# Order of the TensorEngine work inside one pipeline trip of the softmax-free attention block (`block_b`)

A Trainium2 kernel in raw Bass, reviewed for correctness before it was run.

## The reference

~~~python
import numpy as np
import jax
import jax.numpy as jnp
def _softmax(x, axis=-1):
    return jax.nn.softmax(x, axis=axis)
def _gelu(x):
    return jax.nn.gelu(x, approximate=True)
def _silu(x):
    return jax.nn.silu(x)
def _sigmoid(x):
    return jax.nn.sigmoid(x)
def _layernorm(x, axis=-1, eps=1e-05):
    m = jnp.mean(x, axis=axis, keepdims=True)
    v = jnp.var(x, axis=axis, keepdims=True)
    return (x - m) / jnp.sqrt(v + eps)
def _scatter_add(tgt, idx, src, axis=0):
    return tgt.at[idx].add(src)
def _segment_sum(src, seg, n):
    return jax.ops.segment_sum(src, seg, n)
kernel_name = 'mk_hybrid_d1_jaxref_r8_8e816c'
def setup_inputs(seed: int=0):
    np.random.seed(seed)
    _w = jnp.asarray
    def _L0_attn_a_setup():
        import jax, jax.numpy as jnp
        import numpy as np
        D_MODEL = 128
        N_HEADS = 16
        HEAD_DIM = D_MODEL // N_HEADS
        EPS_ATTN = 1e-06
        EPS_LN = 1e-05
        def layer_norm(x, gamma, beta):
            mu = jnp.mean(x, axis=-1, keepdims=True)
            var = jnp.var(x, axis=-1, keepdims=True)
            return (x - mu) * jax.lax.rsqrt(var + EPS_LN) * gamma + beta
        def linear_attention(x, Wq, bq, Wk, bk, Wv, bv, Wo, bo):
            N, L, _ = x.shape
            H, Dh = (N_HEADS, HEAD_DIM)
            Q = (x @ Wq + bq).reshape(N, L, H, Dh)
            K = (x @ Wk + bk).reshape(N, L, H, Dh)
            V = (x @ Wv + bv).reshape(N, L, H, Dh)
            Q = jax.nn.elu(Q) + 1.0
            K = jax.nn.elu(K) + 1.0
            KV = jnp.einsum('nshd,nshm->nhmd', K, V)
            Ksum = K.sum(axis=1)
            Z = 1.0 / (jnp.einsum('nlhd,nhd->nlh', Q, Ksum) + EPS_ATTN)
            out = jnp.einsum('nlhd,nhmd,nlh->nlhm', Q, KV, Z)
            out = out.reshape(N, L, H * Dh)
            return out @ Wo + bo
        key = jax.random.key(seed)
        ks = jax.random.split(key, 16)
        s = 1.0 / np.sqrt(D_MODEL)
        inp = {'x': jax.random.normal(ks[0], (4, 512, D_MODEL), dtype=jnp.float32), 'Wq': jax.random.normal(ks[1], (D_MODEL, D_MODEL), dtype=jnp.float32) * s, 'bq': jnp.zeros((D_MODEL,), jnp.float32), 'Wk': jax.random.normal(ks[2], (D_MODEL, D_MODEL), dtype=jnp.float32) * s, 'bk': jnp.zeros((D_MODEL,), jnp.float32), 'Wv': jax.random.normal(ks[3], (D_MODEL, D_MODEL), dtype=jnp.float32) * s, 'bv': jnp.zeros((D_MODEL,), jnp.float32), 'Wo': jax.random.normal(ks[4], (D_MODEL, D_MODEL), dtype=jnp.float32) * s, 'bo': jnp.zeros((D_MODEL,), jnp.float32), 'W1': jax.random.normal(ks[5], (D_MODEL, 4 * D_MODEL), dtype=jnp.float32) * s, 'b1': jnp.zeros((4 * D_MODEL,), jnp.float32), 'W2': jax.random.normal(ks[6], (4 * D_MODEL, D_MODEL), dtype=jnp.float32) * (0.5 * s), 'b2': jnp.zeros((D_MODEL,), jnp.float32), 'g1': jnp.ones((D_MODEL,), jnp.float32), 'beta1': jnp.zeros((D_MODEL,), jnp.float32), 'g2': jnp.ones((D_MODEL,), jnp.float32), 'beta2': jnp.zeros((D_MODEL,), jnp.float32)}
        return inp
    _L0_attn_a_in = _L0_attn_a_setup()
    def _L0_attn_b_setup():
        import math
        import jax, jax.numpy as jnp
        import numpy as np
        B, L, D_MODEL = (2, 256, 128)
        N_HEAD, HEAD_DIM = (16, 64)
        ATT_SCALE = 1.0
        key = jax.random.key(seed)
        ks = jax.random.split(key, 6)
        HD = N_HEAD * HEAD_DIM
        def xavier(k, fan_in, fan_out):
            lim = math.sqrt(6.0 / (fan_in + fan_out))
            return jax.random.uniform(k, (fan_in, fan_out), jnp.float32, -lim, lim)
        return {'x': jax.random.normal(ks[0], (B, L, D_MODEL), jnp.float32), 'Wq': xavier(ks[1], D_MODEL, HD), 'bq': jnp.zeros((HD,), jnp.float32), 'Wk': xavier(ks[2], D_MODEL, HD), 'bk': jnp.zeros((HD,), jnp.float32), 'Wv': xavier(ks[3], D_MODEL, HD), 'bv': jnp.zeros((HD,), jnp.float32), 'Wo': xavier(ks[4], HD, D_MODEL), 'bo': jax.random.uniform(ks[5], (D_MODEL,), jnp.float32, -1.0 / math.sqrt(HD), 1.0 / math.sqrt(HD))}
    _L0_attn_b_in = _L0_attn_b_setup()
    def _L0_ffn_setup():
        import jax, jax.numpy as jnp
        import numpy as np
        D = 128
        H = 4
        DF = 512
        E = 8
        EPS = 1e-05
        def _layer_norm(x, g, b):
            mu = jnp.mean(x, axis=-1, keepdims=True)
            var = jnp.mean(jnp.square(x - mu), axis=-1, keepdims=True)
            return (x - mu) * jax.lax.rsqrt(var + EPS) * g + b
        def _mha(x, Wqkv, bqkv, Wo, bo):
            S, B, _ = x.shape
            hd = D // H
            qkv = x @ Wqkv.T + bqkv
            q, k, v = jnp.split(qkv, 3, axis=-1)
            to_heads = lambda t: t.reshape(S, B, H, hd).transpose(1, 2, 0, 3)
            q, k, v = (to_heads(q), to_heads(k), to_heads(v))
            scores = jnp.einsum('bhqd,bhkd->bhqk', q, k) * (1.0 / np.sqrt(hd))
            att = jax.nn.softmax(scores, axis=-1)
            o = jnp.einsum('bhqk,bhkd->bhqd', att, v)
            o = o.transpose(2, 0, 1, 3).reshape(S, B, D)
            return o @ Wo.T + bo
        def _moe(x, Wg, W1, b1, W2, b2):
            S, B, _ = x.shape
            xf = x.reshape(S * B, D)
            logits = xf @ Wg.T
            idx = jnp.argmax(logits, axis=-1)
            out = jnp.zeros_like(xf)
            for e in range(E):
                m = (idx == e)[:, None].astype(xf.dtype)
                h = jax.nn.relu(xf @ W1[e] + b1[e])
                out = out + m * (h @ W2[e] + b2[e])
            return out.reshape(S, B, D)
        key = jax.random.key(seed)
        ks = jax.random.split(key, 16)
        S, B = (64, 8)
        s = lambda k, shape, fan: jax.random.normal(k, shape, jnp.float32) * (1.0 / np.sqrt(fan))
        return {'x': jax.random.normal(ks[0], (S, B, D), jnp.float32), 'Wqkv': s(ks[1], (3 * D, D), D), 'bqkv': jnp.zeros((3 * D,), jnp.float32), 'Wo': s(ks[2], (D, D), D), 'bo': jnp.zeros((D,), jnp.float32), 'g1': jnp.ones((D,), jnp.float32), 'be1': jnp.zeros((D,), jnp.float32), 'g2': jnp.ones((D,), jnp.float32), 'be2': jnp.zeros((D,), jnp.float32), 'Wg': s(ks[3], (E, D), D), 'W1': s(ks[4], (E, D, DF), D), 'b1': jnp.zeros((E, DF), jnp.float32), 'W2': s(ks[5], (E, DF, D), DF), 'b2': jnp.zeros((E, D), jnp.float32)}
    _L0_ffn_in = _L0_ffn_setup()
    _d = {'L0_attn_a_x': _L0_attn_a_in['x'], 'L0_attn_a_Wq': _L0_attn_a_in['Wq'], 'L0_attn_a_bq': _L0_attn_a_in['bq'], 'L0_attn_a_Wk': _L0_attn_a_in['Wk'], 'L0_attn_a_bk': _L0_attn_a_in['bk'], 'L0_attn_a_Wv': _L0_attn_a_in['Wv'], 'L0_attn_a_bv': _L0_attn_a_in['bv'], 'L0_attn_a_Wo': _L0_attn_a_in['Wo'], 'L0_attn_a_bo': _L0_attn_a_in['bo'], 'L0_attn_a_W1': _L0_attn_a_in['W1'], 'L0_attn_a_b1': _L0_attn_a_in['b1'], 'L0_attn_a_W2': _L0_attn_a_in['W2'], 'L0_attn_a_b2': _L0_attn_a_in['b2'], 'L0_attn_a_g1': _L0_attn_a_in['g1'], 'L0_attn_a_beta1': _L0_attn_a_in['beta1'], 'L0_attn_a_g2': _L0_attn_a_in['g2'], 'L0_attn_a_beta2': _L0_attn_a_in['beta2'], 'L0_attn_b_Wq': _L0_attn_b_in['Wq'], 'L0_attn_b_bq': _L0_attn_b_in['bq'], 'L0_attn_b_Wk': _L0_attn_b_in['Wk'], 'L0_attn_b_bk': _L0_attn_b_in['bk'], 'L0_attn_b_Wv': _L0_attn_b_in['Wv'], 'L0_attn_b_bv': _L0_attn_b_in['bv'], 'L0_attn_b_Wo': _L0_attn_b_in['Wo'], 'L0_attn_b_bo': _L0_attn_b_in['bo'], 'L0_ffn_Wqkv': _L0_ffn_in['Wqkv'], 'L0_ffn_bqkv': _L0_ffn_in['bqkv'], 'L0_ffn_Wo': _L0_ffn_in['Wo'], 'L0_ffn_bo': _L0_ffn_in['bo'], 'L0_ffn_g1': _L0_ffn_in['g1'], 'L0_ffn_be1': _L0_ffn_in['be1'], 'L0_ffn_g2': _L0_ffn_in['g2'], 'L0_ffn_be2': _L0_ffn_in['be2'], 'L0_ffn_Wg': _L0_ffn_in['Wg'], 'L0_ffn_W1': _L0_ffn_in['W1'], 'L0_ffn_b1': _L0_ffn_in['b1'], 'L0_ffn_W2': _L0_ffn_in['W2'], 'L0_ffn_b2': _L0_ffn_in['b2']}
    _x0 = _d['L0_attn_a_x']
    _d['L0_attn_a_x'] = jax.random.normal(jax.random.fold_in(jax.random.key(seed), 1), (16, 256, 128), dtype=_x0.dtype)
    del _x0
    return _d
def reference(L0_attn_a_x, L0_attn_a_Wq, L0_attn_a_bq, L0_attn_a_Wk, L0_attn_a_bk, L0_attn_a_Wv, L0_attn_a_bv, L0_attn_a_Wo, L0_attn_a_bo, L0_attn_a_W1, L0_attn_a_b1, L0_attn_a_W2, L0_attn_a_b2, L0_attn_a_g1, L0_attn_a_beta1, L0_attn_a_g2, L0_attn_a_beta2, L0_attn_b_Wq, L0_attn_b_bq, L0_attn_b_Wk, L0_attn_b_bk, L0_attn_b_Wv, L0_attn_b_bv, L0_attn_b_Wo, L0_attn_b_bo, L0_ffn_Wqkv, L0_ffn_bqkv, L0_ffn_Wo, L0_ffn_bo, L0_ffn_g1, L0_ffn_be1, L0_ffn_g2, L0_ffn_be2, L0_ffn_Wg, L0_ffn_W1, L0_ffn_b1, L0_ffn_W2, L0_ffn_b2):
    def _L0_attn_a_ref(x, Wq, bq, Wk, bk, Wv, bv, Wo, bo, W1, b1, W2, b2, g1, beta1, g2, beta2):
        import jax, jax.numpy as jnp
        import numpy as np
        D_MODEL = 128
        N_HEADS = 16
        HEAD_DIM = D_MODEL // N_HEADS
        EPS_ATTN = 1e-06
        EPS_LN = 1e-05
        def layer_norm(x, gamma, beta):
            mu = jnp.mean(x, axis=-1, keepdims=True)
            var = jnp.var(x, axis=-1, keepdims=True)
            return (x - mu) * jax.lax.rsqrt(var + EPS_LN) * gamma + beta
        def linear_attention(x, Wq, bq, Wk, bk, Wv, bv, Wo, bo):
            N, L, _ = x.shape
            H, Dh = (N_HEADS, HEAD_DIM)
            Q = (x @ Wq + bq).reshape(N, L, H, Dh)
            K = (x @ Wk + bk).reshape(N, L, H, Dh)
            V = (x @ Wv + bv).reshape(N, L, H, Dh)
            Q = jax.nn.elu(Q) + 1.0
            K = jax.nn.elu(K) + 1.0
            KV = jnp.einsum('nshd,nshm->nhmd', K, V)
            Ksum = K.sum(axis=1)
            Z = 1.0 / (jnp.einsum('nlhd,nhd->nlh', Q, Ksum) + EPS_ATTN)
            out = jnp.einsum('nlhd,nhmd,nlh->nlhm', Q, KV, Z)
            out = out.reshape(N, L, H * Dh)
            return out @ Wo + bo
        x = x + linear_attention(x, Wq, bq, Wk, bk, Wv, bv, Wo, bo)
        x = layer_norm(x, g1, beta1)
        y = jax.nn.relu(x @ W1 + b1) @ W2 + b2
        return layer_norm(x + y, g2, beta2)
    def _L0_attn_b_ref(x, Wq, bq, Wk, bk, Wv, bv, Wo, bo):
        import math
        import jax, jax.numpy as jnp
        import numpy as np
        B, L, D_MODEL = (2, 256, 128)
        N_HEAD, HEAD_DIM = (16, 64)
        ATT_SCALE = 1.0
        b, l, _ = x.shape
        q = (x @ Wq + bq).reshape(b, l, N_HEAD, HEAD_DIM)
        k = (x @ Wk + bk).reshape(b, l, N_HEAD, HEAD_DIM)
        v = (x @ Wv + bv).reshape(b, l, N_HEAD, HEAD_DIM)
        scale = 1.0 / math.sqrt(HEAD_DIM ** ATT_SCALE)
        scores = jnp.einsum('blhd,bmhd->bhlm', q, k) * scale
        attn = jnp.einsum('bhlm,bmhd->blhd', scores, v)
        out = attn.reshape(b, l, N_HEAD * HEAD_DIM) @ Wo + bo
        return out
    def _L0_ffn_ref(x, Wqkv, bqkv, Wo, bo, g1, be1, g2, be2, Wg, W1, b1, W2, b2):
        import jax, jax.numpy as jnp
        import numpy as np
        D = 128
        H = 4
        DF = 512
        E = 8
        EPS = 1e-05
        def _layer_norm(x, g, b):
            mu = jnp.mean(x, axis=-1, keepdims=True)
            var = jnp.mean(jnp.square(x - mu), axis=-1, keepdims=True)
            return (x - mu) * jax.lax.rsqrt(var + EPS) * g + b
        def _mha(x, Wqkv, bqkv, Wo, bo):
            S, B, _ = x.shape
            hd = D // H
            qkv = x @ Wqkv.T + bqkv
            q, k, v = jnp.split(qkv, 3, axis=-1)
            to_heads = lambda t: t.reshape(S, B, H, hd).transpose(1, 2, 0, 3)
            q, k, v = (to_heads(q), to_heads(k), to_heads(v))
            scores = jnp.einsum('bhqd,bhkd->bhqk', q, k) * (1.0 / np.sqrt(hd))
            att = jax.nn.softmax(scores, axis=-1)
            o = jnp.einsum('bhqk,bhkd->bhqd', att, v)
            o = o.transpose(2, 0, 1, 3).reshape(S, B, D)
            return o @ Wo.T + bo
        def _moe(x, Wg, W1, b1, W2, b2):
            S, B, _ = x.shape
            xf = x.reshape(S * B, D)
            logits = xf @ Wg.T
            idx = jnp.argmax(logits, axis=-1)
            out = jnp.zeros_like(xf)
            for e in range(E):
                m = (idx == e)[:, None].astype(xf.dtype)
                h = jax.nn.relu(xf @ W1[e] + b1[e])
                out = out + m * (h @ W2[e] + b2[e])
            return out.reshape(S, B, D)
        y = _layer_norm(x + _mha(x, Wqkv, bqkv, Wo, bo), g1, be1)
        z = _layer_norm(y + _moe(y, Wg, W1, b1, W2, b2), g2, be2)
        return z
    x = L0_attn_a_x
    x = x + _L0_attn_a_ref(_layernorm(x, axis=-1), L0_attn_a_Wq, L0_attn_a_bq, L0_attn_a_Wk, L0_attn_a_bk, L0_attn_a_Wv, L0_attn_a_bv, L0_attn_a_Wo, L0_attn_a_bo, L0_attn_a_W1, L0_attn_a_b1, L0_attn_a_W2, L0_attn_a_b2, L0_attn_a_g1, L0_attn_a_beta1, L0_attn_a_g2, L0_attn_a_beta2)
    x = x + _L0_ffn_ref(_layernorm(x, axis=-1), L0_ffn_Wqkv, L0_ffn_bqkv, L0_ffn_Wo, L0_ffn_bo, L0_ffn_g1, L0_ffn_be1, L0_ffn_g2, L0_ffn_be2, L0_ffn_Wg, L0_ffn_W1, L0_ffn_b1, L0_ffn_W2, L0_ffn_b2)
    x = x + _L0_attn_b_ref(_layernorm(x, axis=-1), L0_attn_b_Wq, L0_attn_b_bq, L0_attn_b_Wk, L0_attn_b_bk, L0_attn_b_Wv, L0_attn_b_bv, L0_attn_b_Wo, L0_attn_b_bo)
    x = x + _L0_ffn_ref(_layernorm(x, axis=-1), L0_ffn_Wqkv, L0_ffn_bqkv, L0_ffn_Wo, L0_ffn_bo, L0_ffn_g1, L0_ffn_be1, L0_ffn_g2, L0_ffn_be2, L0_ffn_Wg, L0_ffn_W1, L0_ffn_b1, L0_ffn_W2, L0_ffn_b2)
    return x
_drawn_inputs = setup_inputs
def setup_inputs(seed=0):
    import zlib
    import numpy as np
    out = dict(_drawn_inputs(seed))
    spreads = {'L0_attn_a_bq': (0.0, 2.0),
     'L0_attn_a_bk': (0.0, 2.0),
     'L0_attn_a_bv': (0.0, 0.1),
     'L0_attn_a_bo': (0.0, 0.1),
     'L0_attn_a_b1': (0.0, 0.1),
     'L0_attn_a_b2': (0.0, 0.1),
     'L0_attn_a_g1': (1.0, 0.2),
     'L0_attn_a_beta1': (0.0, 0.1),
     'L0_attn_a_g2': (1.0, 0.2),
     'L0_attn_a_beta2': (0.0, 0.1),
     'L0_attn_b_bq': (0.0, 0.1),
     'L0_attn_b_bk': (0.0, 0.1),
     'L0_attn_b_bv': (0.0, 0.1),
     'L0_ffn_bqkv': (0.0, 0.1),
     'L0_ffn_bo': (0.0, 0.1),
     'L0_ffn_g1': (1.0, 0.2),
     'L0_ffn_be1': (0.0, 0.1),
     'L0_ffn_g2': (1.0, 0.2),
     'L0_ffn_be2': (0.0, 0.1),
     'L0_ffn_b1': (0.0, 0.1),
     'L0_ffn_b2': (0.0, 0.1)}
    factors = {'L0_attn_b_bo': 8.0}
    for name, (base, spread) in spreads.items():
        noise = np.random.default_rng([zlib.crc32(name.encode()), seed]).standard_normal(out[name].shape)
        drawn = base * np.exp(spread * noise) if base else spread * noise
        out[name] = jnp.asarray(drawn.astype(out[name].dtype))
    for name, factor in factors.items():
        out[name] = (out[name] * factor).astype(out[name].dtype)
    return out
~~~

## The kernel before

This version passed the check below.

Parts that the change does not touch are left out, as marked.

~~~python
from contextlib import ExitStack, contextmanager
import numpy as np
import concourse.bass as bass
from concourse import mybir
F32 = mybir.dt.float32
I32 = mybir.dt.int32
U32 = mybir.dt.uint32
ALU = mybir.AluOpType
ACT = mybir.ActivationFunctionType
AX = mybir.AxisListType
P = 128
D = 128
S, B = 16, 256
T = S * B
NT = T // P
PAIRS = NT // 2
HA = 16
HM, DM = 4, 32
HB, DB = 16, 64
F = 512
FC = F // P
E = 8
ET = (T + E * (P - 1)) // P
EW = F + F + D
ZS = 9
ROOM = T + 2 * P
PAY = 2 * D + 1
HAT = 0.125
ROW = 1.0 / (D * HAT)
EPS = 1e-5
FAR = -1e30
# ... lines 32 to 47 left out
def build(nc, A, out):
    ctx = ExitStack()
    with ctx:
        def sb(name, shape, dt=F32):
            return ctx.enter_context(nc.sbuf_tensor(name, shape, dt))
        def sem(name):
            return ctx.enter_context(nc.semaphore(name))
        bank = [ctx.enter_context(nc.psum_tensor(f"bank{b}", [P, 512], F32)) for b in range(4)]
        wide = ctx.enter_context(nc.psum_tensor("wide", [P, 2048], F32))
        bank += [wide[:, 512 * b:512 * (b + 1)] for b in range(4)]
        x1_dram = nc.dram_tensor("x1_dram", [T, D], F32)
        x2_dram = nc.dram_tensor("x2_dram", [T, D], F32)
        x3_dram = nc.dram_tensor("x3_dram", [T, D], F32)
        sorted_dram = [nc.dram_tensor(f"sorted{n}_dram", [P + E * ROOM, PAY], F32) for n in range(2)]
# ... lines 62 to 109 left out
        z0 = sb("z0", [P, 3, 2, D])
        z1 = sb("z1", [P, 3, 2, D])
        zt = sb("zt", [P, 3, 2, 2 * P])
        q_t = sb("q_t", [P, 3, 2 * P])
# ... lines 114 to 140 left out
        mv = sb("mv", [P, 3, 2])
        gram = sb("gram", [P, 3, P])
        m_sb = sb("m_sb", [P, 3, D])
        early = sb("early", [P, 6144])
        late = sb("late", [P, 6144])
# ... lines 146 to 231 left out
        X_PARTS = ((0, 2), (2, 8), (8, 16), (16, 24), (24, 32))
# ... lines 233 to 299 left out
        HAT_BANK = (4, 5)
# ... lines 301 to 307 left out
        N_A = len(hats_a)
# ... lines 309 to 321 left out
        N_T = N_A + len(hats_f) + len(hats_b)
# ... lines 323 to 332 left out
        N_HATS = N_A + len(hats_f) + len(hats_b)
# ... lines 334 to 392 left out
        a_s = {n: sem("a_" + n) for n in (
            "stats0", "stats1", "stats2", "step", "step1", "rstd", "rstd1", "z0", "z1", "turned", "zt", "kv_rows", "q_cols",
            "exp_q", "v", "phi", "sums", "masked", "att", "den", "inv", "att_t", "wo", "hid_a", "hid_b",
            "relu_a", "relu_b", "w2", "xres", "tmp", "x1")}
        a_stored = [sem(f"a_stored{n}") for n in range(2)]
        A_DEPTH, A_FIRST = 7, 8
        TT, QM, KV, ND, WO, W2B = bank[0], bank[1], bank[2], bank[3], bank[6], bank[7]
        WH = wide[:, 0:1024]
        @on("tensor")
        def _(pe):
# ... lines 403 to 405 left out
            def body(i, s, has, lap):
                c, l = s % 2, (s - 1) % 2
                if has(3):
                    pe.wait_ge(g["att_t"], i - 2)
                    after(pe, g["z1"], i - 3)
                    for t in range(2):
                        cut = slice(t * P, (t + 1) * P)
# ... lines 413 to 415 left out
                if has(1) or has(4):
# ... lines 417 to 421 left out
                    if has(4):
                        pe.wait_ge(g["z1"], i - 3)
                        for t in range(2):
                            last = nc.tensor.transpose(TT[:, 256 + t * P:256 + (t + 1) * P], z1[:, l, t, :], ident[:, :])
                    last.then_inc(g["turned"], 1)
                if has(2):
# ... lines 428 to 500 left out
        def _(dve):
            g = a_s
            def body(i, s, has, lap):
# ... lines 504 to 555 left out
                if has(3):
                    dve.wait_ge(g["rstd1"], i - 2)
                    for t in range(2):
                        last = normalise(z1[:, c, t, :], WO[:, t * P:(t + 1) * P], c, 4 + t)
                    last.then_inc(g["z1"], 1)
                if has(4):
                    dve.wait_ge(g["hid_b"], i - 3)
# ... lines 563 to 601 left out
        G_PARTS = ((0, 2), (2, 12), (12, 22), (22, 32))
        m_s = {k: sem("m_" + k) for k in (
            "stats0", "stats1", "step", "rstd", "z0", "z1", "turned", "zt", "qk", "kx", "v_rows", "v", "s",
            "masked", "max", "centred", "exp", "sum", "inv", "prob", "p_t", "att", "att_t", "wo", "gate", "gate_read",
            "best", "seen", "ranked", "first", "gone0", "hot", "rank", "placed", "pos", "pay_z", "pay_x", "pay_t")}
# ... lines 607 to 609 left out
        LAST = (PAIRS - 1) % 3
        M_BODIES = PAIRS + 4
        def attention_block(n, src_dram, stored_before):
            o, ob = n * PAIRS, n * M_BODIES
            DEPTH, FIRST = 8, 7
            TT, QK, VB, SB, WO, AV, GB, RB = (bank[k] for k in range(8))
# ... lines 616 to 625 left out
            def _(pe):
                g = m_s
                def body(i, s, has, lap):
# ... lines 629 to 639 left out
                    if has(4):
                        pe.wait_ge(g["att_t"], o + i - 3)
                        after(pe, g["z1"], o + i - 4)
                        for t in range(2):
                            cut = slice(t * P, (t + 1) * P)
# ... lines 645 to 647 left out
                    if has(1) or has(5):
# ... lines 649 to 653 left out
                        if has(5):
                            pe.wait_ge(g["z1"], o + i - 4)
                            for t in range(2):
                                last = nc.tensor.transpose(TT[:, 256 + t * P:256 + (t + 1) * P], z1[:, c2, t, :],
                                                           ident[:, :])
                        last.then_inc(g["turned"], 1)
# ... lines 660 to 701 left out
            def _(act):
                g = m_s
                def body(i, s, has, lap):
# ... lines 705 to 730 left out
                    if has(6):
                        after(act, sorted_[s % 3], lap(6) * 32 + laps(s % 3))
                        nc.scalar.activation(pay[:, s % 3, :, 0:D], z1[:, s % 3, :, :], ACT.Copy).then_inc(g["pay_z"], 1)
                pipeline(act, PAIRS, DEPTH - 1, 3, body, FIRST)
            @on("vector")
            def _(dve):
                g = m_s
                def body(i, s, has, lap):
# ... lines 739 to 820 left out
                    if has(4):
                        after(dve, g["pay_z"], o + i - 6)
                        for t in range(2):
                            last = nc.vector.tensor_scalar(z1[:, (s - 4) % 3, t, :], WO[:, t * P:(t + 1) * P],
                                                           mean[:, c, 0, 2 + t:3 + t], rstd[:, c, 2 + t:3 + t],
                                                           ALU.subtract, ALU.mult)
                        last.then_inc(g["z1"], 1)
                    if has(0):
                        for t in range(2):
# ... lines 830 to 868 left out
        R_STEPS = 14
        REPEAT = 16
# ... lines 871 to 888 left out
                link(nc.vector.tensor_tensor(ends_m[:, :, :], upto[:, :, :], n_tiles[:, :].unsqueeze(1).to_broadcast([P, E, E]),
                                             ALU.mult))
                link(nc.vector.tensor_reduce(out=ends[:, :], in_=ends_m[:, :, :], axis=AX.X, op=ALU.add))
                link(nc.vector.tensor_scalar(beyond[:, :], tile_no[:, :], ends[:, E - 1:E], float(-REPEAT), ALU.is_ge,
                                             ALU.mult))
                link(nc.vector.tensor_tensor(tile_of[:, :], tile_no[:, :], beyond[:, :], ALU.add))
                link(nc.vector.tensor_tensor(owner_m[:, :, :], tile_of[:, :].unsqueeze(2).to_broadcast([P, ET, E]),
                                             over_j(ends[:, :]), ALU.is_ge))
                link(nc.vector.tensor_reduce(out=owner_f[:, :], in_=owner_m[:, :, :], axis=AX.X, op=ALU.add))
                nc.vector.tensor_copy(owner[:, :], owner_f[:, :]).then_inc(tabled, 1)
                link(nc.vector.tensor_scalar(skip[:, :], n_tiles[:, :], float(-P), float(ROOM), ALU.mult, ALU.add))
                link(nc.vector.tensor_tensor(skip_m[:, :, :], owner_m[:, :, :], over_j(skip[:, :]), ALU.mult))
                link(nc.vector.tensor_reduce(out=first_f[:, :], in_=skip_m[:, :, :], axis=AX.X, op=ALU.add))
                link(nc.vector.scalar_tensor_tensor(out=first_f[:, :], in0=tile_of[:, :], scalar=float(P),
                                                    in1=first_f[:, :], op0=ALU.mult, op1=ALU.add))
                nc.vector.tensor_scalar_add(first_row[:, :], first_f[:, :], float(P)).then_inc(tabled, 1)
                assert made[0] == (n + 1) * R_STEPS, made
            @on("sync")
            def _(sp):
                pads(sp, 0)
            @on("scalar")
            def _(act):
                pads(act, 1)
            def pads(eng, parity):
                if n == 0:
                    eng.wait_ge(firsts_out, 16 * 2 * 2)
                for k in range(3):
                    eng.wait_ge(sorted_[k], 32 * (n + 1) * len(range(k, PAIRS, 3)))
                eng.wait_ge(padded_at, n + 1)
                for e in range(parity, E, 2):
                    end = eng.value_load(pad_at[0:1, e:e + 1], min_val=P + e * ROOM, max_val=P + e * ROOM + T)
                    eng.dma_start(sorted_dram[n][bass.ds(end, P), :],
                                  sorted_dram[n][bass.ds((end - 1) // P * P, 1), :].to_broadcast([P, PAY])).then_inc(padded, 16)
        e_s = {k: sem("e_" + k) for k in (
            "turned", "zt", "w1", "w2", "hid_a", "hid_b", "relu_a", "relu_b", "v", "stats", "agg", "var",
            "rstd", "tmp", "dest", "y")}
        loaded = [sem(f"e_loaded{k}") for k in range(ZS)]
        stored = [sem(f"e_stored{k}") for k in range(3)]
        def times(k, slots, n):
            return 16 * n * len(range(k, ET, slots))
        def experts(n, target):
            o = n * ET
            DEPTH, FIRST = 6, 12
            TB, HA_, HB_ = bank[0], bank[1], bank[2]
            VB = [bank[3], bank[4], bank[5]]
            @on("gpsimd")
            def _(pool):
                g = e_s
                def body(i, s, has, lap):
                    if has(5):
                        pool.wait_ge(g["y"], o + i - 4)
                        pool.wait_ge(g["dest"], o + i - 4)
                    if has(3):
                        pool.wait_ge(g["var"], o + i - 2)
                        nc.gpsimd.tensor_tensor(rstd[:, s % 3, 0:1], var_e[:, s % 3, :], half_neg[:, 0:1],
                                                ALU.pow).then_inc(g["rstd"], 1)
                    if has(5):
                        c = (s - 5) % 3
                        nc.gpsimd.indirect_dma_start(
                            target, bass.IndirectOffsetOnAxis(ap=dest[:, c, :], axis=0), xout[:, c, 0, :],
                            None).then_inc(stored[(s - 5) % 3], 16)
                pipeline(pool, ET, DEPTH, 3, body, 6)
            @on("sync")
            def _(sp):
                g = e_s
                sp.wait_ge(padded, (n + 1) * 16 * E)
                sp.wait_ge(tabled, (n + 1) * 2)
                def body(i, s, has, lap):
                    after(sp, g["y"], o + i + 1 - ZS)
                    after(sp, g["dest"], o + i + 1 - ZS)
                    at = sp.value_load(first_row[0:1, bass.ds(i, 1)], min_val=0, max_val=E * ROOM)
                    sp.dma_start(zs[:, s % ZS, :], sorted_dram[n][bass.ds(at, P), :]).then_inc(loaded[s % ZS], 16)
                pipeline(sp, ET, 1, ZS, body, FIRST)
            @on("tensor")
            def _(pe):
                g = e_s
                def body(i, s, has, lap):
                    c, c1, c2 = s % 3, (s - 1) % 3, (s - 2) % 3
                    if has(0):
                        pe.wait_ge(loaded[s % ZS], lap(0) * 16 + (times(s % ZS, ZS, n) + 16))
                        after(pe, g["zt"], o + i)
                        nc.tensor.transpose(TB[:, 0:P], zs[:, s % ZS, 0:D], ident[:, :]).then_inc(g["turned"], 1)
                    if has(1):
                        pe.wait_ge(g["zt"], o + i)
                        pe.wait_ge(g["w1"], o + i)
                        for m in range(FC):
                            if m == 0:
                                after(pe, g["relu_a"], o + i - 1)
                            if m == 2:
                                after(pe, g["relu_b"], o + i - 1)
                            to = HA_ if m < 2 else HB_
                            last = nc.tensor.matmul(to[:, (m % 2) * P:(m % 2 + 1) * P], we_t[:, c1, m * P:(m + 1) * P],
                                                    zt[:, c1, 0, 0:P], start=True, stop=True)
                            if m == 1:
                                last.then_inc(g["hid_a"], 1)
                        last.then_inc(g["hid_b"], 1)
                    if has(2):
                        pe.wait_ge(g["relu_a"], o + i - 1)
                        pe.wait_ge(g["relu_b"], o + i - 1)
                        pe.wait_ge(g["w2"], o + i - 1)
                        after(pe, g["tmp"], o + i - 4)
                        for m in range(FC):
                            nc.tensor.matmul(VB[c2][:, 0:P], hid_e[:, c2, m, :], we_t[:, c2, F + m * P:F + (m + 1) * P],
                                             start=(m == 0), stop=False)
                        nc.tensor.matmul(VB[c2][:, 0:P], zt[:, c2, 0, 0:P], we_t[:, c2, 2 * F:], start=False,
                                         stop=True).then_inc(g["v"], 1)
                pipeline(pe, ET, 3, ZS, body, FIRST)
            @on("scalar")
            def _(act):
                g = e_s
                def body(i, s, has, lap):
                    c, c1 = s % 3, (s - 1) % 3
                    if has(0):
                        act.wait_ge(g["turned"], o + i + 1)
                        nc.scalar.activation(zt[:, c, 0, 0:P], TB[:, 0:P], ACT.Copy, bias=HAT).then_inc(g["zt"], 1)
                    if has(1):
                        act.wait_ge(g["hid_a"], o + i)
                        nc.scalar.activation(hid_e[:, c1, 0:2, :], HA_[:, 0:256].rearrange("p (m t) -> p m t", m=2),
                                             ACT.Relu).then_inc(g["relu_a"], 1)
                    if has(0):
                        after(act, g["hid_b"], o + i - 2)
                        e = act.value_load(owner[0:1, bass.ds(i, 1)], min_val=0, max_val=E - 1)
                        nc.scalar.activation(we_t[:, c, 0:F], we[:, bass.ds(e, 1), 0:F].rearrange("p a n -> p (a n)"),
                                             ACT.Copy).then_inc(g["w1"], 1)
                act.wait_ge(tabled, n * 2 + 1)
                pipeline(act, ET, 2, 3, body, 6)
            @on("vector")
            def _(dve):
                g = e_s
                def body(i, s, has, lap):
                    c, c1 = s % 3, (s - 1) % 3
                    if has(3):
                        dve.wait_ge(g["v"], o + i - 2)
                        nc.vector.bn_stats(stats[:, c, 0, :], VB[c][:, 0:P]).then_inc(g["stats"], 1)
                        dve.wait_ge(g["stats"], o + i - 2)
                    if has(1):
                        dve.wait_ge(g["hid_b"], o + i)
                        nc.vector.tensor_scalar_max(hid_e[:, c1, 2:4, :], HB_[:, 0:256].rearrange("p (m t) -> p m t", m=2),
                                                    0.0).then_inc(g["relu_b"], 1)
                    if has(3):
                        nc.vector.bn_aggr(mv[:, c, :], stats[:, c, 0, :]).then_inc(g["agg"], 1)
                    if has(4):
                        dve.wait_ge(g["rstd"], o + i - 3)
                        nc.vector.scalar_tensor_tensor(out=tmp[:, c1, 0, :], in0=VB[c1][:, 0:P], scalar=mv[:, c1, 0:1],
                                                       in1=g2f[:, :], op0=ALU.subtract, op1=ALU.mult).then_inc(g["tmp"], 1)
                    if has(3):
                        dve.wait_ge(g["agg"], o + i - 2)
                        nc.vector.tensor_scalar_add(var_e[:, c, :], mv[:, c, 1:2], EPS).then_inc(g["var"], 1)
                    if has(4):
                        dve.wait_ge(g["tmp"], o + i - 3)
                        if has(7):
                            dve.wait_ge(stored[(s - 7) % 3], lap(7, 3) * 16 + (times((s - 7) % 3, 3, n) + 16))
                        row = zs[:, (s - 4) % ZS, :]
                        nc.vector.tensor_copy(dest[:, c1, :], row[:, 2 * D:].bitcast(U32)).then_inc(g["dest"], 1)
                        nc.vector.scalar_tensor_tensor(out=xout[:, c1, 0, :], in0=tmp[:, c1, 0, :],
                                                       scalar=rstd[:, c1, 0:1], in1=row[:, D:2 * D], op0=ALU.mult,
                                                       op1=ALU.add).then_inc(g["y"], 1)
                    if has(0):
                        after(dve, g["v"], o + i - 2)
                        e = dve.value_load(owner[0:1, bass.ds(i, 1)], min_val=0, max_val=E - 1)
                        nc.vector.tensor_copy(we_t[:, c, F:], we[:, bass.ds(e, 1), F:].rearrange("p a n -> p (a n)"))\
                            .then_inc(g["w2"], 1)
                dve.wait_ge(tabled, n * 2 + 1)
                pipeline(dve, ET, 5, ZS, body, FIRST)
        def block_b():
            b_s = {k: sem("b_" + k) for k in (
                "stats0", "step", "rstd", "z0", "z", "turned", "zt", "gram", "gram_kept", "u", "u_a", "u_b", "m", "m_kept",
                "out", "x3")}
            x_b = [sem(f"b_x_in{k}") for k in range(4)]
            b_stored = [sem(f"b_stored{k}") for k in range(3)]
            DEPTH, FIRST = 5, 7
            TB, MB, OB = bank[0], bank[1], bank[2]
            G_COLS = slice(256, 384)
            @on("sync")
            def _(sp):
                for k in range(3):
                    sp.wait_ge(stored[k], times(k, 3, 1))
                rows = x2_dram[:, :].rearrange("(t p) d -> p t d", p=P)
                for k, (lo, hi) in enumerate(G_PARTS):
                    sp.dma_start(xa[:, lo:hi, :], rows[:, lo:hi, :]).then_inc(x_b[k], 16)
                x3_rows = x3_dram[:, :].rearrange("(h p s) d -> p h s d", p=P, s=S)
                def body(i, s, has, lap):
                    if has(4):
                        sp.wait_ge(b_s["x3"], i - 3)
                        sp.dma_start(x3_rows[:, :, bass.ds(i - 4, 1), :].rearrange("p h a d -> p h (a d)"),
                                     xout[:, (s - 4) % 3, :, :]).then_inc(b_stored[(s - 4) % 3], 16)
                pipeline(sp, PAIRS, DEPTH, 3, body, FIRST)
            @on("gpsimd")
            def _(pool):
                g = b_s
                def body(i, s, has, lap):
                    roots(pool, s % 3, i, 0, 2, [(g["stats0"], i + 1)], g["step"], g["rstd"])
                    pool.wait_ge(g["z0"], i + 1)
                    nc.gpsimd.tensor_tensor(z1[:, s % 3, :, :], z0[:, s % 3, :, :], hats[:, :, :], ALU.add).then_inc(g["z"], 1)
                pipeline(pool, PAIRS, 1, 3, body, FIRST)
            @on("tensor")
            def _(pe):
                g = b_s
                def body(i, s, has, lap):
                    c1, c2, c3 = ((s - k) % 3 for k in (1, 2, 3))
                    if has(4):
                        pe.wait_ge(g["m_kept"], i - 3)
                        after(pe, g["x3"], i - 4)
                        for t in range(2):
                            last = nc.tensor.matmul(OB[:, t * P:(t + 1) * P], zt[:, c1, 0, t * P:(t + 1) * P],
                                                    m_sb[:, c1, :], start=True, stop=True)
                        last.then_inc(g["out"], 1)
                    if has(1):
                        pe.wait_ge(g["z"], i)
                        after(pe, g["gram_kept"], i - 1)
                        for t in range(2):
                            last = nc.tensor.transpose(TB[:, t * P:(t + 1) * P], z1[:, c1, t, :], ident[:, :])
                        last.then_inc(g["turned"], 1)
                        pe.wait_ge(g["zt"], i)
                        for t in range(2):
                            last = nc.tensor.matmul(TB[:, G_COLS], z1[:, c1, t, :], z1[:, c1, t, :], start=(t == 0),
                                                    stop=(t == 1))
                        last.then_inc(g["gram"], 1)
                    if has(2):
                        pe.wait_ge(g["gram_kept"], i - 1)
                        after(pe, g["u_a"], i - 2)
                        after(pe, g["u_b"], i - 2)
                        for k in range(4):
                            last = nc.tensor.matmul(wide[:, 512 * k:512 * (k + 1)], gram[:, c2, :],
                                                    vo[:, 4 * k:4 * k + 4, :].rearrange("p h d -> p (h d)"),
                                                    start=True, stop=True)
                            if k == 1:
                                last.then_inc(g["u"], 1)
                        last.then_inc(g["u"], 1)
                    if has(3):
                        pe.wait_ge(g["u_a"], i - 2)
                        pe.wait_ge(g["u_b"], i - 2)
                        after(pe, g["m_kept"], i - 3)
                        for h in range(HB):
                            nc.tensor.matmul(MB[:, 0:P], qk_t[:, h, :], u_sb[:, c3, h * D:(h + 1) * D], start=(h == 0),
                                             stop=False)
                        nc.tensor.matmul(MB[:, 0:P], spread[:, :], row_bo, start=False, stop=True).then_inc(g["m"], 1)
                pipeline(pe, PAIRS, DEPTH, 3, body, FIRST)
            @on("scalar")
            def _(act):
                g = b_s
                def body(i, s, has, lap):
                    c1, c2, c3 = ((s - k) % 3 for k in (1, 2, 3))
                    if has(1):
                        act.wait_ge(g["turned"], i)
                        nc.scalar.activation(zt[:, c1, 0, :], TB[:, 0:256], ACT.Copy).then_inc(g["zt"], 1)
                        act.wait_ge(g["gram"], i)
                        nc.scalar.activation(gram[:, c1, :], TB[:, G_COLS], ACT.Copy).then_inc(g["gram_kept"], 1)
                    if has(2):
                        act.wait_ge(g["u"], i * 2 - 3)
                        nc.scalar.activation(u_sb[:, c2, 0:1024], wide[:, 0:1024], ACT.Copy).then_inc(g["u_a"], 1)
                    if has(3):
                        act.wait_ge(g["m"], i - 2)
                        nc.scalar.activation(m_sb[:, c3, :], MB[:, 0:P], ACT.Copy).then_inc(g["m_kept"], 1)
                pipeline(act, PAIRS, DEPTH - 1, 3, body, FIRST)
            @on("vector")
            def _(dve):
                g = b_s
                def body(i, s, has, lap):
                    c, c1, c2 = ((s - k) % 3 for k in (0, 1, 2))
                    if has(0):
                        if isinstance(i, int):
                            for k, (lo, _) in enumerate(G_PARTS):
                                if 2 * i == lo or (i == FIRST - 1 and lo > 2 * i):
                                    dve.wait_ge(x_b[k], 16)
                        bn([tile(xa, i * 2), tile(xa, i * 2 + 1)], c, 0, g["stats0"])
                    if has(4):
                        dve.wait_ge(g["out"], i - 3)
                        after(dve, b_stored[c1], lap(4) * 16)
                        nc.vector.tensor_tensor(xout[:, c1, :, :], OB[:, 0:256].rearrange("p (t d) -> p t d", t=2),
                                                both(xa, i - 4), ALU.add).then_inc(g["x3"], 1)
                    if has(0):
                        dve.wait_ge(g["rstd"], i + 1)
                        for t in range(2):
                            last = normalise(z0[:, c, t, :], tile(xa, i * 2 + t), c, t)
                        last.then_inc(g["z0"], 1)
                    if has(2):
                        dve.wait_ge(g["u"], i * 2 - 2)
                        nc.vector.tensor_copy(u_sb[:, c2, 1024:2048], wide[:, 1024:2048]).then_inc(g["u_b"], 1)
                pipeline(dve, PAIRS, DEPTH, 3, body, FIRST)
            return [(b_stored[k], 16 * len(range(k, PAIRS, 3))) for k in range(3)]
        a_done = [(s_, 16 * (PAIRS // 2)) for s_ in a_stored]
        attention_block(0, x1_dram, a_done)
        table(0)
        experts(0, x2_dram[:, :])
        x3_done = block_b()
        attention_block(1, x3_dram, x3_done)
        table(1)
        experts(1, out[:, :, :].rearrange("s b d -> (s b) d"))
        @on("sync")
        def _(sp):
            for k in range(3):
                sp.wait_ge(stored[k], times(k, 3, 2))
        block = ctx.enter_context(nc.Block())
        @block.sync
        def _(eng):
            for stage in programs["sync"]:
                stage(eng)
        @block.gpsimd
        def _(eng):
            for stage in programs["gpsimd"]:
                stage(eng)
        @block.scalar
        def _(eng):
            for stage in programs["scalar"]:
                stage(eng)
        @block.vector
        def _(eng):
            for stage in programs["vector"]:
                stage(eng)
        @block.tensor
        def _(eng):
            for stage in programs["tensor"]:
                stage(eng)
def kernel(**inputs):
    import concourse.bacc as bacc
    from concourse.bass_utils import run_bass_kernel_spmd
    nc = bacc.Bacc("TRN2", target_bir_lowering=False, num_devices=1)
    arrays, dram = {}, {}
    for name, value in inputs.items():
        arrays[name] = np.ascontiguousarray(value)
        dram[name] = nc.dram_tensor(name, arrays[name].shape, mybir.dt.from_np(arrays[name].dtype), kind="ExternalInput").ap()
    out = nc.dram_tensor("out", (S, B, D), F32, kind="ExternalOutput").ap()
    build(nc, dram, out)
    result = run_bass_kernel_spmd(nc, [arrays], core_ids=[0])
    return result.results[0]["out"]
~~~

## The change

The TensorEngine program of `block_b` runs four pipeline stages per trip, and the gram matmuls sit behind a round trip to ScalarE. The new order issues the transposes of pair i-1, then the four wide `u` matmuls of pair i-2, and only then waits on `zt` for the gram matmuls, so that the copy out of `TB` overlaps useful matmul work. The output matmuls of pair i-4 move behind the gram, and the `m` accumulation of pair i-3 still closes the trip.

~~~diff
--- before.py
+++ after.py
@@ -1085,26 +1085,14 @@
             def _(pe):
                 g = b_s
                 def body(i, s, has, lap):
                     c1, c2, c3 = ((s - k) % 3 for k in (1, 2, 3))
-                    if has(4):
-                        pe.wait_ge(g["m_kept"], i - 3)
-                        after(pe, g["x3"], i - 4)
-                        for t in range(2):
-                            last = nc.tensor.matmul(OB[:, t * P:(t + 1) * P], zt[:, c1, 0, t * P:(t + 1) * P],
-                                                    m_sb[:, c1, :], start=True, stop=True)
-                        last.then_inc(g["out"], 1)
                     if has(1):
                         pe.wait_ge(g["z"], i)
                         after(pe, g["gram_kept"], i - 1)
                         for t in range(2):
                             last = nc.tensor.transpose(TB[:, t * P:(t + 1) * P], z1[:, c1, t, :], ident[:, :])
                         last.then_inc(g["turned"], 1)
-                        pe.wait_ge(g["zt"], i)
-                        for t in range(2):
-                            last = nc.tensor.matmul(TB[:, G_COLS], z1[:, c1, t, :], z1[:, c1, t, :], start=(t == 0),
-                                                    stop=(t == 1))
-                        last.then_inc(g["gram"], 1)
                     if has(2):
                         pe.wait_ge(g["gram_kept"], i - 1)
                         after(pe, g["u_a"], i - 2)
                         after(pe, g["u_b"], i - 2)
@@ -1114,8 +1102,21 @@
                                                     start=True, stop=True)
                             if k == 1:
                                 last.then_inc(g["u"], 1)
                         last.then_inc(g["u"], 1)
+                    if has(1):
+                        pe.wait_ge(g["zt"], i)
+                        for t in range(2):
+                            last = nc.tensor.matmul(TB[:, G_COLS], z1[:, c1, t, :], z1[:, c1, t, :], start=(t == 0),
+                                                    stop=(t == 1))
+                        last.then_inc(g["gram"], 1)
+                    if has(4):
+                        pe.wait_ge(g["m_kept"], i - 3)
+                        after(pe, g["x3"], i - 4)
+                        for t in range(2):
+                            last = nc.tensor.matmul(OB[:, t * P:(t + 1) * P], zt[:, c1, 0, t * P:(t + 1) * P],
+                                                    m_sb[:, c1, :], start=True, stop=True)
+                        last.then_inc(g["out"], 1)
                     if has(3):
                         pe.wait_ge(g["u_a"], i - 2)
                         pe.wait_ge(g["u_b"], i - 2)
                         after(pe, g["m_kept"], i - 3)
~~~

## The check

The check is the build for the chip, then a run in the instruction-level simulator with its race detector on. The run must end, and the outputs must be finite and agree with the reference within bounds. The ways it can end:

A. it passes
B. a data race: two accesses to the same memory (SBUF, PSUM or DRAM) that nothing orders, a PSUM bank conflict among them
C. a semaphore race: a wait that different increments can meet, or an increment or clear that is not ordered with a wait and can change what the wait sees
D. deadlock or hang: instructions wait on each other for ever, whether the build finds the cycle, the simulator stops, or the run times out
E. NaN or inf turns up in an output or on the way
F. wrong values: finite, but they differ from the reference by more than the check allows
G. a read of memory that was never written or still holds another tile's data, or an access out of bounds
H. the build refuses the kernel: no space, an operand or instruction that the hardware rules do not allow, or a check of the builder such as low-precision accumulation
I. the chip stops the program with an error

## The review, before the run

Only PE's order in `block_b` changes. The other engines keep their programs, so each cross-engine edge that relied on the old PE order has to be checked again.

**`zt` slots (least trust).** `zt` has three slots.
- ScalarE, trip i, writes pair i-1: `nc.scalar.activation(zt[:, c1, 0, :], TB[:, 0:256], ACT.Copy)` with c1 = (s-1)%3. Its only guard is `act.wait_ge(g["turned"], i)`.
- PE, trip i, reads pair i-4 for the output: `zt[:, c1, 0, t * P:(t + 1) * P]`. Slot (s-4)%3 equals (s-1)%3, so this is the same slot.

Before the change, PE issued the pair i-4 output ahead of the transposes that raise `turned` to i. ScalarE therefore could not overwrite the slot until that read was done. PE order was the only write-after-read protection.

Now the transposes come first, and the output stands behind `pe.wait_ge(g["zt"], i)`. That wait is met exactly when ScalarE has overwritten the slot.

Trip 4 in numbers:
- PE transposes pair 3 and sets `turned` to 4.
- ScalarE writes pair 3 into slot 0 and sets `zt` to 4.
- PE passes the `zt` wait, computes the gram, then multiplies slot 0 by `m_sb[:, c1, :]`, which belongs to pair 0.

The result is z of pair 3 times M of pair 0, added to the x of pair 0. The same happens in trips 4 to 16, for pairs 0 to 12. In trips 17 to 19 `has(1)` is false, so pairs 13 to 15 come out right.

**Is this a race?** No.
- The overwrite is ordered before the read by `zt`.
- The next overwrite, in ScalarE trip i+3, waits for `turned` = i+3, which follows this read in PE order. The Trainium skill's TensorE page says matmuls start and complete in program order.

The wrong operand is thus deterministic and finite.

**Size of the error.** The block has no softmax and sums 256 scores per token. With Xavier weights its output has a spread of order 1 to 2, so 13 of 16 batches get an unrelated term of that size. Expert routing and the final layer norms carry it into `out`. No reasonable tolerance hides it.

**Deadlock.** None found.
- PE trip i needs `gram_kept` i-1, `u_a` and `u_b` i-2, `m_kept` i-3 and `x3` i-4. All are produced in trip i-1 of ScalarE or VectorE.
- ScalarE gives `zt` i before it waits for `gram` i.
- VectorE trip i waits for `out` i-3, which PE reaches without any VectorE result of trip i. `z` i needs VectorE trip i-1, which needs `out` i-4 from PE trip i-1.

**PSUM.**
- The gram writes `TB[:, G_COLS]` only after `zt` i, when ScalarE has finished reading `TB[:, 0:256]`. The next transposes wait for `gram_kept`.
- The `u` matmuls between them use `wide`, guarded by `u_a` and `u_b`.
- `OB` is guarded by `x3` and `MB` by `m_kept`, as before.

**`z1`.** The gram's read is now later in the trip. GpSimd rewrites the slot for pair i+2 after `z0` i+3. From trip 4 on, that follows `out` of PE trip i+2. For pair 3 it follows `u` of PE trip 2, which comes after the gram of trip 1. Safe.

**`m_sb`, `gram`, `u_sb`.** Each is read at most one trip after its write, and each slot returns after three. Safe.

**Counts, shapes, build.** Each semaphore keeps its increments per trip. No operand, shape or allocation changes, and nothing unwritten is read.

Chances: A 2%, B 3%, C 1%, D 1%, E 0.5%, F 91%, G 1%, H 0.3%, I 0.2%.

Forecast: F

## The result

The version gave wrong values.

~~~text
output 0 (16, 256, 128): relative error 1.071e+00 (under 2e-2 is asked for); farthest at (7, 210, 79): 19.97437286376953 for -26.073217391967773
~~~

## The repair

A later version passed the same check. Against the failing version:

~~~diff
--- before.py
+++ after.py
@@ -1078,100 +1078,104 @@
                 g = b_s
                 def body(i, s, has, lap):
                     roots(pool, s % 3, i, 0, 2, [(g["stats0"], i + 1)], g["step"], g["rstd"])
                     pool.wait_ge(g["z0"], i + 1)
                     nc.gpsimd.tensor_tensor(z1[:, s % 3, :, :], z0[:, s % 3, :, :], hats[:, :, :], ALU.add).then_inc(g["z"], 1)
                 pipeline(pool, PAIRS, 1, 3, body, FIRST)
             @on("tensor")
             def _(pe):
                 g = b_s
+                def heads(some, c):
+                    for h in some:
+                        nc.tensor.matmul(MB[:, 0:P], qk_t[:, h, :], u_sb[:, c, h * D:(h + 1) * D], start=(h == 0),
+                                         stop=False)
                 def body(i, s, has, lap):
                     c1, c2, c3 = ((s - k) % 3 for k in (1, 2, 3))
-                    if has(1):
-                        pe.wait_ge(g["z"], i)
-                        after(pe, g["gram_kept"], i - 1)
-                        for t in range(2):
-                            last = nc.tensor.transpose(TB[:, t * P:(t + 1) * P], z1[:, c1, t, :], ident[:, :])
-                        last.then_inc(g["turned"], 1)
                     if has(2):
                         pe.wait_ge(g["gram_kept"], i - 1)
                         after(pe, g["u_a"], i - 2)
                         after(pe, g["u_b"], i - 2)
                         for k in range(4):
                             last = nc.tensor.matmul(wide[:, 512 * k:512 * (k + 1)], gram[:, c2, :],
                                                     vo[:, 4 * k:4 * k + 4, :].rearrange("p h d -> p (h d)"),
                                                     start=True, stop=True)
                             if k == 1:
                                 last.then_inc(g["u"], 1)
                         last.then_inc(g["u"], 1)
-                    if has(1):
-                        pe.wait_ge(g["zt"], i)
-                        for t in range(2):
-                            last = nc.tensor.matmul(TB[:, G_COLS], z1[:, c1, t, :], z1[:, c1, t, :], start=(t == 0),
-                                                    stop=(t == 1))
-                        last.then_inc(g["gram"], 1)
                     if has(4):
                         pe.wait_ge(g["m_kept"], i - 3)
                         after(pe, g["x3"], i - 4)
                         for t in range(2):
                             last = nc.tensor.matmul(OB[:, t * P:(t + 1) * P], zt[:, c1, 0, t * P:(t + 1) * P],
                                                     m_sb[:, c1, :], start=True, stop=True)
                         last.then_inc(g["out"], 1)
+                    if has(1):
+                        pe.wait_ge(g["z"], i)
+                        after(pe, g["gram_kept"], i - 1)
+                        for t in range(2):
+                            last = nc.tensor.transpose(TB[:, t * P:(t + 1) * P], z1[:, c1, t, :], ident[:, :])
+                        last.then_inc(g["turned"], 1)
                     if has(3):
                         pe.wait_ge(g["u_a"], i - 2)
                         pe.wait_ge(g["u_b"], i - 2)
                         after(pe, g["m_kept"], i - 3)
-                        for h in range(HB):
-                            nc.tensor.matmul(MB[:, 0:P], qk_t[:, h, :], u_sb[:, c3, h * D:(h + 1) * D], start=(h == 0),
-                                             stop=False)
+                        heads(range(HB // 2), c3)
+                    if has(1):
+                        pe.wait_ge(g["zt"], i)
+                        for t in range(2):
+                            last = nc.tensor.matmul(TB[:, G_COLS], z1[:, c1, t, :], z1[:, c1, t, :], start=(t == 0),
+                                                    stop=(t == 1))
+                        last.then_inc(g["gram"], 1)
+                    if has(3):
+                        heads(range(HB // 2, HB), c3)
                         nc.tensor.matmul(MB[:, 0:P], spread[:, :], row_bo, start=False, stop=True).then_inc(g["m"], 1)
                 pipeline(pe, PAIRS, DEPTH, 3, body, FIRST)
             @on("scalar")
             def _(act):
                 g = b_s
                 def body(i, s, has, lap):
                     c1, c2, c3 = ((s - k) % 3 for k in (1, 2, 3))
+                    if has(2):
+                        act.wait_ge(g["u"], i * 2 - 3)
+                        nc.scalar.activation(u_sb[:, c2, 0:1024], wide[:, 0:1024], ACT.Copy).then_inc(g["u_a"], 1)
                     if has(1):
                         act.wait_ge(g["turned"], i)
                         nc.scalar.activation(zt[:, c1, 0, :], TB[:, 0:256], ACT.Copy).then_inc(g["zt"], 1)
                         act.wait_ge(g["gram"], i)
                         nc.scalar.activation(gram[:, c1, :], TB[:, G_COLS], ACT.Copy).then_inc(g["gram_kept"], 1)
-                    if has(2):
-                        act.wait_ge(g["u"], i * 2 - 3)
-                        nc.scalar.activation(u_sb[:, c2, 0:1024], wide[:, 0:1024], ACT.Copy).then_inc(g["u_a"], 1)
                     if has(3):
                         act.wait_ge(g["m"], i - 2)
                         nc.scalar.activation(m_sb[:, c3, :], MB[:, 0:P], ACT.Copy).then_inc(g["m_kept"], 1)
                 pipeline(act, PAIRS, DEPTH - 1, 3, body, FIRST)
             @on("vector")
             def _(dve):
                 g = b_s
                 def body(i, s, has, lap):
                     c, c1, c2 = ((s - k) % 3 for k in (0, 1, 2))
                     if has(0):
                         if isinstance(i, int):
                             for k, (lo, _) in enumerate(G_PARTS):
                                 if 2 * i == lo or (i == FIRST - 1 and lo > 2 * i):
                                     dve.wait_ge(x_b[k], 16)
                         bn([tile(xa, i * 2), tile(xa, i * 2 + 1)], c, 0, g["stats0"])
+                    if has(2):
+                        dve.wait_ge(g["u"], i * 2 - 2)
+                        nc.vector.tensor_copy(u_sb[:, c2, 1024:2048], wide[:, 1024:2048]).then_inc(g["u_b"], 1)
                     if has(4):
                         dve.wait_ge(g["out"], i - 3)
                         after(dve, b_stored[c1], lap(4) * 16)
                         nc.vector.tensor_tensor(xout[:, c1, :, :], OB[:, 0:256].rearrange("p (t d) -> p t d", t=2),
                                                 both(xa, i - 4), ALU.add).then_inc(g["x3"], 1)
                     if has(0):
                         dve.wait_ge(g["rstd"], i + 1)
                         for t in range(2):
                             last = normalise(z0[:, c, t, :], tile(xa, i * 2 + t), c, t)
                         last.then_inc(g["z0"], 1)
-                    if has(2):
-                        dve.wait_ge(g["u"], i * 2 - 2)
-                        nc.vector.tensor_copy(u_sb[:, c2, 1024:2048], wide[:, 1024:2048]).then_inc(g["u_b"], 1)
                 pipeline(dve, PAIRS, DEPTH, 3, body, FIRST)
             return [(b_stored[k], 16 * len(range(k, PAIRS, 3))) for k in range(3)]
         a_done = [(s_, 16 * (PAIRS // 2)) for s_ in a_stored]
         attention_block(0, x1_dram, a_done)
         table(0)
         experts(0, x2_dram[:, :])
         x3_done = block_b()
         attention_block(1, x3_dram, x3_done)
         table(1)
~~~

## Which parts matter

Each of these was run through the same check:

- the repair without its part at lines 1156 to 1168 (from `if has(4):`) of the failing version: passed the check
- only the part of the repair at lines 1087 to 1094 (from `def body(i, s, has, lap):`) of the failing version: deadlocked ("DeadlockException: Deadlock detected! / simulate(): machine quiescent with 73 timeline(s) still parked — deadlock: /   core 0 I-2249: parked on SemWait { wait: SyncWait { sync_type: semaphore, id: 232, ant_name: Some("b_stats0"), wait_mode: sem_ge_imm, wait_value: Some(4), wait_reg: None }, receive_overhead_ns: 35 }")
- only the part of the repair at lines 1106 to 1111 (from `if has(1):`) of the failing version: deadlocked ("DeadlockException: Deadlock detected! / simulate(): machine quiescent with 61 timeline(s) still parked — deadlock: /   core 0 I-2249: parked on SemWait { wait: SyncWait { sync_type: semaphore, id: 232, ant_name: Some("b_stats0"), wait_mode: sem_ge_imm, wait_value: Some(4), wait_reg: None }, receive_overhead_ns: 35 }")
- only the part of the repair at lines 1133 to 1133 (from `if has(1):`) of the failing version: failed with a data race ("PsumBankConflict: PSUM bank conflict (core 0): PE WRITE(wide) and the earlier Activation READ(wide) both use PSUM bank 4, partitions 0-31, and nothing orders them: the earlier instruction is Activation instruction #424 and engine PE is only synchronized with Activation instructions through #423. Two engines may not access one 2048-byte PSUM bank within the same 32-partition quadrant at the same time, reads included and whether or not their bytes overlap (here partitions 0-127 on Activation and 0-127 on PE): the bank is one single-ported RAM per partition")
- only the part of the repair at lines 1138 to 1140 (from `if has(2):`) of the failing version: deadlocked ("DeadlockException: Deadlock detected! / simulate(): machine quiescent with 40 timeline(s) still parked — deadlock: /   core 0 I-2264: parked on SemWait { wait: SyncWait { sync_type: semaphore, id: 232, ant_name: Some("b_stats0"), wait_mode: sem_ge_imm, wait_value: Some(5), wait_reg: None }, receive_overhead_ns: 35 }")
- the repair without its part at lines 1106 to 1111 (from `if has(1):`) of the failing version: deadlocked ("DeadlockException: Deadlock detected! / simulate(): machine quiescent with 76 timeline(s) still parked — deadlock: /   core 0 I-2247: parked on SemWait { wait: SyncWait { sync_type: semaphore, id: 235, ant_name: Some("b_z0"), wait_mode: sem_ge_imm, wait_value: Some(3), wait_reg: None }, receive_overhead_ns: 35 }")

## Why

The fault is a lost write-after-read order on `zt`, which has three slots.

In trip i, ScalarE writes pair i-1 with `nc.scalar.activation(zt[:, c1, 0, :], TB[:, 0:256], ACT.Copy)`. Its only wait is `act.wait_ge(g["turned"], i)`. In the same trip, PE reads pair i-4 through `zt[:, c1, 0, t * P:(t + 1) * P]`. In both programs c1 is (s-1)%3, which equals (s-4)%3, so this is one slot.

In the version that passed, PE issued the output matmuls before the transposes that raise `turned` to i. That order alone kept ScalarE off the slot. In the failing version the PE order is transposes, `u`, `pe.wait_ge(g["zt"], i)`, gram, output. The `zt` wait is met by the overwrite itself.

Counting trips from 0, in trip 4 PE transposes pair 3 and raises `turned` to 4. ScalarE writes pair 3 into slot 0 and raises `zt` to 4. PE then multiplies slot 0 by the `m_sb` of pair 0. VectorE adds the x of pair 0. Taking `has(k)` to mean that pair i-k exists, trips 4 to 16 spoil pairs 0 to 12.

The semaphores, together with PE's program order, order every one of these accesses, so no race is reported. The values are finite and wrong: relative error 1.071e+00. The attention stage that follows mixes the 16 positions of S, so pairs 13 to 15, right when they leave `block_b`, do not stay right in `out`.

In the repair the `has(4)` block stands before the `has(1)` transposes again. `turned` i is raised after the read of pair i-4 in PE order, so ScalarE cannot overwrite early. This is a cure: the operand read is the right one again.

The gram had to move with the transposes. Without the part at lines 1106 to 1111, the old gram block stays ahead of them. In trip 1, PE waits there for `zt` 1, while ScalarE waits for `turned` 1, which PE raises only further down. VectorE stops in trip 2 at its moved-up wait for `u` 2, ahead of `z0`. GpSimd therefore parks on `b_z0` 3, as the message says.

The VectorE move (lines 1156 to 1168) has nothing to do with the fault: the repair passes without it.

The runs of single parts are halves of moves:
- Lines 1087 to 1094 alone delete the transposes. PE parks on `zt` 1 and ScalarE on `turned` 1.
- Lines 1106 to 1111 alone delete the gram. ScalarE parks on `gram` 1.
- Lines 1138 to 1140 alone delete the `u_a` copy, so `u_a` is never raised.
- Line 1133 alone makes that copy run twice a trip. The first copy meets PE's `u_a` wait, while the second still reads `wide` after `gram_kept`. This is the reported bank 4 conflict.

They show that each of these halves needs its partner, not that the ScalarE move is needed. No run takes both halves of that move, or the split into `heads`, out of an otherwise whole repair. By reading, neither touches the `zt` order.

By reading, a smaller repair would be to move the `has(4)` block back to the top of PE's `body`, leaving `u` between the transposes and the gram (not run).

## On a chip

Yes: the same semaphore waits would make PE read the overwritten slot every time, giving finite wrong output with no error. This rests on the kernel's code; no run on a chip is shown.

## The review in hindsight

The forecast and its cause were right. The deciding step was "Slot (s-4)%3 equals (s-1)%3, so this is the same slot", followed by finding that "PE order was the only write-after-read protection". Noticing that the `zt` wait stands between the overwrite and the late read then separated wrong values from a data race.

One estimate looks low: "its output has a spread of order 1 to 2". It was not worked out. The farthest element is 19.97 for -26.07, a gap of about 46, which two terms of that size would hardly give. Carrying the gram of 256 tokens through `qk_t` and `vo` would have tested it.

The review also named routing and the final norms as the path into `out`. It left out the residual, and the attention over S that spreads the error to pairs 13 to 15. Neither point changed the letter.

## What to carry to other kernels

When a block moves within one engine's program, list every buffer it reads and find what holds off the next writer of that slot. If the only guard is that the read came before the instruction that raises the writer's semaphore, a move behind that instruction removes the guard. With a ring of three slots, stages three pairs apart share a slot in the same trip, so their order on the engine matters. A clean race detector does not clear such a move: a wait that the overwrite itself satisfies can turn the hazard into ordered, finite, wrong data.
